# A change to a kernel

A Trainium2 kernel in Tile. Each change is traced through the code before it is run; then its result is given, and at the end why.

## The reference

~~~python
import numpy as np
import jax
import jax.numpy as jnp
def _softmax(x, axis=-1):
    return jax.nn.softmax(x, axis=axis)
def _gelu(x):
    return jax.nn.gelu(x, approximate=True)
def _silu(x):
    return jax.nn.silu(x)
def _sigmoid(x):
    return jax.nn.sigmoid(x)
def _layernorm(x, axis=-1, eps=1e-05):
    m = jnp.mean(x, axis=axis, keepdims=True)
    v = jnp.var(x, axis=axis, keepdims=True)
    return (x - m) / jnp.sqrt(v + eps)
def _scatter_add(tgt, idx, src, axis=0):
    return tgt.at[idx].add(src)
def _segment_sum(src, seg, n):
    return jax.ops.segment_sum(src, seg, n)
kernel_name = 'mk_adaln_ffn_d1_seqx_r4_4a0a41'
def setup_inputs(seed: int=0):
    np.random.seed(seed)
    _w = jnp.asarray
    def _rec_inputs():
        import jax
        import jax.numpy as jnp
        _rk = jax.random.key(seed)
        x = -7.109e-05 + 0.9999 * jax.random.normal(jax.random.fold_in(_rk, 1), (2, 1024, 256), jnp.float32)
        _lenS = 1024 - jax.random.randint(jax.random.fold_in(_rk, 7), (2,), 0, max(1, 1024 // 4) + 1, jnp.int32)
        _lenS2 = 1024 - jax.random.randint(jax.random.fold_in(_rk, 8), (2,), 0, max(1, 1024 // 4) + 1, jnp.int32)
        cond_1024 = 0.00191187 + 0.999416 * jax.random.normal(jax.random.fold_in(_rk, 11), (2, 256), jnp.float32)
        return (x, cond_1024)
    x, cond_1024 = _rec_inputs()
    def _L0_cond_setup():
        import jax, jax.numpy as jnp
        import numpy as np
        N, T, D, H = (64, 64, 256, 256)
        key = jax.random.key(seed)
        k1, k2, k3, k4 = jax.random.split(key, 4)
        x = jax.random.normal(k1, (N, T, D), dtype=jnp.float32)
        h0 = jax.random.normal(k2, (N, H), dtype=jnp.float32)
        Wx = jax.random.normal(k3, (D, H), dtype=jnp.float32) / jnp.sqrt(jnp.float32(D))
        Wh = jax.random.normal(k4, (H, H), dtype=jnp.float32) / jnp.sqrt(jnp.float32(H))
        b = jnp.zeros((H,), dtype=jnp.float32)
        return {'x': x, 'h0': h0, 'Wx': Wx, 'Wh': Wh, 'b': b}
    _L0_cond_all = _L0_cond_setup()
    _L0_cond_in = {k: v for k, v in _L0_cond_all.items() if k in ('Wx', 'Wh', 'b')}
    del _L0_cond_all
    def _L0_ffn_setup():
        import jax, jax.numpy as jnp
        import numpy as np
        B, S, H = (2, 512, 256)
        E, I, K = (8, 1024, 2)
        def _moe_forward(x, gate_w, wg, wu, wd):
            b, s, h = x.shape
            x_flat = x.reshape(-1, h)
            logits = x_flat @ gate_w.T
            top_v, top_i = jax.lax.top_k(logits, K)
            probs = jax.nn.softmax(top_v.astype(jnp.float32), axis=-1).astype(logits.dtype)
            one_hot = jax.nn.one_hot(top_i, E, dtype=probs.dtype)
            combine = jnp.einsum('tk,tke->et', probs, one_hot)
            def body(acc, ws):
                wge, wue, wde, we = ws
                hidden = jax.nn.silu(x_flat @ wge.T) * (x_flat @ wue.T)
                return (acc + we[:, None] * (hidden @ wde.T), None)
            out, _ = jax.lax.scan(body, jnp.zeros_like(x_flat), (wg, wu, wd, combine))
            return out.reshape(b, s, h)
        key = jax.random.key(seed)
        ks = jax.random.split(key, 5)
        scale_h = 1.0 / np.sqrt(H)
        scale_i = 1.0 / np.sqrt(I)
        x = jax.random.normal(ks[0], (B, S, H), dtype=jnp.float32)
        gate_w = jax.random.normal(ks[1], (E, H), dtype=jnp.float32) * scale_h
        wg = jax.random.normal(ks[2], (E, I, H), dtype=jnp.float32) * scale_h
        wu = jax.random.normal(ks[3], (E, I, H), dtype=jnp.float32) * scale_h
        wd = jax.random.normal(ks[4], (E, H, I), dtype=jnp.float32) * scale_i
        return {'x': x, 'gate_w': gate_w, 'wg': wg, 'wu': wu, 'wd': wd}
    _L0_ffn_all = _L0_ffn_setup()
    _L0_ffn_in = {k: v for k, v in _L0_ffn_all.items() if k in ('gate_w', 'wg', 'wu', 'wd')}
    del _L0_ffn_all
    return {'x': x, 'cond_1024': cond_1024, 'L0_cond_Wx': _L0_cond_in['Wx'], 'L0_cond_Wh': _L0_cond_in['Wh'], 'L0_cond_b': _L0_cond_in['b'], 'L0_ffn_gate_w': _L0_ffn_in['gate_w'], 'L0_ffn_wg': _L0_ffn_in['wg'], 'L0_ffn_wu': _L0_ffn_in['wu'], 'L0_ffn_wd': _L0_ffn_in['wd']}
def reference(x, cond_1024, L0_cond_Wx, L0_cond_Wh, L0_cond_b, L0_ffn_gate_w, L0_ffn_wg, L0_ffn_wu, L0_ffn_wd):
    import jax
    import jax.numpy as jnp
    def _L0_cond_ref(x, h0, Wx, Wh, b):
        import jax, jax.numpy as jnp
        import numpy as np
        N, T, D, H = (64, 64, 256, 256)
        xW = jnp.einsum('ntd,dh->nth', x, Wx) + b
        def step(prev_h, xw_t):
            next_h = jnp.tanh(xw_t + prev_h @ Wh)
            return (next_h, next_h)
        _, hs = jax.lax.scan(step, h0, jnp.swapaxes(xW, 0, 1))
        return jnp.swapaxes(hs, 0, 1)
    def _L0_ffn_ref(x, gate_w, wg, wu, wd):
        import jax, jax.numpy as jnp
        import numpy as np
        B, S, H = (2, 512, 256)
        E, I, K = (8, 1024, 2)
        def _moe_forward(x, gate_w, wg, wu, wd):
            b, s, h = x.shape
            x_flat = x.reshape(-1, h)
            logits = x_flat @ gate_w.T
            top_v, top_i = jax.lax.top_k(logits, K)
            probs = jax.nn.softmax(top_v.astype(jnp.float32), axis=-1).astype(logits.dtype)
            one_hot = jax.nn.one_hot(top_i, E, dtype=probs.dtype)
            combine = jnp.einsum('tk,tke->et', probs, one_hot)
            def body(acc, ws):
                wge, wue, wde, we = ws
                hidden = jax.nn.silu(x_flat @ wge.T) * (x_flat @ wue.T)
                return (acc + we[:, None] * (hidden @ wde.T), None)
            out, _ = jax.lax.scan(body, jnp.zeros_like(x_flat), (wg, wu, wd, combine))
            return out.reshape(b, s, h)
        return _moe_forward(x, gate_w, wg, wu, wd)
    x = x + _L0_ffn_ref(_L0_cond_ref(x, cond_1024, L0_cond_Wx, L0_cond_Wh, L0_cond_b), L0_ffn_gate_w, L0_ffn_wg, L0_ffn_wu, L0_ffn_wd)
    return x
_drawn_inputs = setup_inputs
def setup_inputs(seed=0):
    import zlib
    import numpy as np
    out = dict(_drawn_inputs(seed))
    spreads = {'L0_cond_b': (0.0, 0.1)}
    factors = {}
    for name, (base, spread) in spreads.items():
        noise = np.random.default_rng([zlib.crc32(name.encode()), seed]).standard_normal(out[name].shape)
        drawn = base * np.exp(spread * noise) if base else spread * noise
        out[name] = jnp.asarray(drawn.astype(out[name].dtype))
    for name, factor in factors.items():
        out[name] = (out[name] * factor).astype(out[name].dtype)
    return out
~~~

## The kernel

This version passes the check below. Parts that the changes do not touch are left out, as marked.

~~~python
import bisect
import heapq
from contextlib import ExitStack
import concourse.bass as bass
import concourse.tile as tile
from concourse import mybir
from concourse._compat import with_exitstack
F32 = mybir.dt.float32
F16 = mybir.dt.float16
I32 = mybir.dt.int32
U32 = mybir.dt.uint32
AF = mybir.ActivationFunctionType
ALU = mybir.AluOpType
AX = mybir.AxisListType
PSUM = bass.MemoryType.PSUM
DRAM = bass.MemoryType.DRAM
T, NB, D, E, I = 1024, 2, 256, 8, 1024
NTOK = T * NB
BLK = 128
CAP = NTOK
LROWS = E * CAP + BLK
PAD0 = NTOK
HROW = 256
REC = 8 + 12288
PIECES = [(0, 8 + 2048)] + [(8 + 2048 * j, 8 + 2048 * (j + 1)) for j in (1, 2, 3)] + [(8 + 8192 + 2048 * j, 8 + 8192 + 2048 * (j + 1)) for j in (0, 1)]
NWB = 5
EXP23 = float(1 << 23)
ROUNDS = [30] + [22] * 45 + [4]
FIRST_BLOCK_ROUND = 11
AHEAD = 0
FIRST = 16
KICK = 340
HALVES = 4
PRE = 1
def worst_pending(rounds, cap=BLK, n=E):
    s = [0] * (n + 1)
    def tidy(v):
        for k in range(2, n + 1):
            v[k] = min(v[k], int(v[k - 1] * k / (k - 1)))
        for k in range(n - 1, 0, -1):
            v[k] = min(v[k], v[k + 1])
    for f, nb in rounds:
        s = [0] + [s[k] + (f // 2 if k == 1 else f) for k in range(1, n + 1)]
        tidy(s)
        for _ in range(nb):
            m = [0] * (n + 1)
            for k in range(1, n + 1):
                a = s[k + 1] * k / (k + 1) if k < n else s[n] * (n - 1) / n
                m[k] = int(max(a, s[k] - cap, 0))
            s = m
            tidy(s)
    return s
def block_plan():
    per_round = [1 if FIRST_BLOCK_ROUND <= r < len(ROUNDS) - 1 else 0 for r in range(len(ROUNDS))]
    per_round[FIRST_BLOCK_ROUND] += AHEAD
    per_round[-2] += PRE
    s = worst_pending([(2 * NB * n, b) for n, b in zip(ROUNDS[:-1], per_round)])
    return per_round, [s[k] // k + NB * ROUNDS[-1] for k in range(1, E + 1)]
LAT = {"PE": 230, "ACT": 200, "DVE": 180, "POOL": 250, "SP": 100}
SELF = {"PE": 0, "ACT": 140, "DVE": 130, "POOL": 150, "SP": 0}
EDGE, EDGE_B = 700.0, 300.0
COLD, WARM = 750.0, 744.0
SLOT = 239.0
PAUSE = 7000.0
SLACK = 3000.0
BIG = 200000
QUEUED = 1500.0
RES = {
# ... lines 69 to 72 left out
class Task:
    __slots__ = ("eng", "dur", "fn", "preds", "succs", "prio", "ready", "start", "left", "dma", "fixed", "seq", "after")
class Plan:
    def __init__(self):
        self.tasks = []
        self.writer = {}
        self.readers = {}
    def add(self, eng, dur, fn, r=(), w=(), prio=9, dma=0, fixed=None, after=None):
        t = Task()
        t.eng, t.dur, t.fn, t.prio, t.dma, t.fixed, t.after = eng, dur, fn, prio, dma, fixed, after
        t.preds, t.succs, t.ready, t.start = {}, [], 0.0, None
        t.seq = len(self.tasks)
        for x in r:
            if x in self.writer:
                t.preds[self.writer[x].seq] = self.writer[x]
        for x in w:
            if x in self.writer:
                t.preds[self.writer[x].seq] = self.writer[x]
            for q in self.readers.get(x, ()):
                t.preds[q.seq] = q
        t.preds.pop(t.seq, None)
        for x in r:
            self.readers.setdefault(x, []).append(t)
        for x in w:
            self.writer[x] = t
            self.readers[x] = []
        self.tasks.append(t)
        return t
    def schedule(self, nsteps, kick=None, pauses=()):
        base = [0.0]
# ... lines 103 to 129 left out
        hw_free = [0.0]
        late = 0.0
        self.lates = []
        def free_end(t):
            return t.start + (t.dur * 1.92 if t.eng == "PE" and t.fixed is None and t.start < warm else t.dur)
        def edge(t, q):
            if (t.fixed is not None and q.fixed is not None) or t.start >= base[-1]:
                return 0.0
            return EDGE_B if t.prio >= 10 else EDGE
        def finish(t):
            nonlocal late
            if t.fixed is not None:
                late = max(late, t.ready - t.start)
                self.lates.append((t.ready - t.start, t))
            if t.dma:
                at = t.start + t.dur
                if t.eng == "SP":
                    at = hw_free[0] = max(hw_free[0] + 25.0, at) + 450.0
                dma_free[0] = max(at + 650.0, dma_free[0]) + 20.0 + t.dma / 360.0
                done = dma_free[0] + 950.0 + SLACK
            for q in t.succs:
                if t.dma:
                    at = done
                elif q.eng == t.eng:
                    at = free_end(t) + SELF[t.eng]
                else:
                    at = free_end(t) + LAT[t.eng] + edge(t, q)
                q.ready = max(q.ready, at)
                q.left -= 1
                if q.left == 0:
                    put(q)
        fixedq = []
        def put(q):
            if q.fixed is not None:
                heapq.heappush(fixedq, (base[q.fixed[0]] + q.fixed[1], q.seq, q))
            else:
                avail[q.eng].append(q)
        for t in self.tasks:
            t.left = len(t.preds)
# ... lines 169 to 173 left out
        done = 0
# ... lines 175 to 197 left out
        self.late = late
        self.end = max(t.start for t in self.tasks)
        return sorted(self.tasks, key=lambda t: (t.start, t.seq))
@with_exitstack
def rnn_moe_kernel(ctx: ExitStack, tc: tile.TileContext, xk, xtb, h0k, wx, wh, bias, gateT, wcat, out):
    nc = tc.nc
    ctx.enter_context(tc.manual_schedule(engines=None))
    cp = ctx.enter_context(tc.tile_pool(name="const", bufs=1))
    pp = ctx.enter_context(tc.tile_pool(name="psum", bufs=1, space=PSUM))
    dp = ctx.enter_context(tc.tile_pool(name="dram", bufs=1, space=DRAM))
    def sb(name, shape, dt=F32):
        return cp.tile([128] + list(shape), dt, name=name)
    def ps(name):
        return pp.tile([128, 512], F32, name=name)
    rec = dp.tile([E, 128, REC // 2], I32, name="rec")
    Ld = dp.tile([LROWS, 2], I32, name="Ld")
    Hd = dp.tile([NTOK + BLK, HROW], I32, name="Hd")
    XB = [ps(f"xb{i}") for i in range(3)]
    GU = [ps(f"gu{i}") for i in range(2)]
    YB, MR, MB = ps("yb"), ps("mr"), ps("mb")
    Wi = [sb(f"w{i}", [REC // 2], I32) for i in range(NWB)]
    W = [q.bitcast(F16) for q in Wi]
# ... lines 220 to 229 left out
    XQ = [(0, 1024), (1024, 2048), (2048, 3072), (3072, 3584), (3584, 4096)]
    def load_x(c0, c1):
        par, k, i0 = c0 // 2048, c0 // 1024 % 2, c0 % 1024
        nc.sync.dma_start(xall[:, c0:c1], xk[par, :, k].rearrange("p s b -> p (s b)")[:, i0 : i0 + c1 - c0])
# ... lines 234 to 257 left out
    def pow2(name, sq, n):
        a = sb(name + "_sq", [n])
        qi = sb(name + "_qi", [n], I32)
        q = sb(name + "_q", [n])
        return a, qi, q
    def scale_bits(o, q, mul, add):
        nc.vector.tensor_scalar(o, q, mul * EXP23, add * EXP23, ALU.mult, ALU.add)
    pid = sb("pid", [1])
# ... lines 266 to 268 left out
    iota8 = sb("iota8", [8])
    nc.vector.tensor_copy(iota8, iota8i)
    tie = sb("tie", [8])
# ... lines 272 to 278 left out
    padrow = sb("padrow", [1])
# ... lines 280 to 286 left out
    tailb = sb("tailb", [8])
    nc.vector.tensor_scalar(tailb, iota8, float(CAP), None, ALU.mult)
    headb = sb("headb", [8])
# ... lines 290 to 293 left out
    ttr = nc.vector.tensor_tensor_reduce
    def squares(e, src, col):
        w = src.shape[-1]
        if e == 0:
            nc.scalar.activation(junk32[0 : src.shape[0], 0:w], src, AF.Square, accum_out=acc[0 : src.shape[0], col : col + 1])
        else:
            ttr(junk32[0 : src.shape[0], 512 : 512 + w], src, src, 1.0, 0.0, ALU.mult, ALU.add, accum_out=acc[0 : src.shape[0], col : col + 1])
    squares(0, flat(wx32), 2)
    for q, (c0, c1) in enumerate(XQ):
# ... lines 303 to 330 left out
    zreg = nc.scalar.alloc_register("zscale")
    def split_x(f, src, c0, c1):
        d1, d2, sr = x1[f][:, :, c0:c1], x2[f][:, :, c0:c1], src[:, :, c0:c1]
        return (
            lambda: nc.scalar.activation(d1, sr, AF.Copy, scale=sx),
            lambda: nc.vector.scalar_tensor_tensor(d2, sr, sx, d1, ALU.mult, ALU.subtract),
        )
# ... lines 338 to 369 left out
    add = plan.add
# ... lines 371 to 378 left out
    def step_bank(t):
        f, s = bank_of[t]
        bank, res = (GU[t % 2], f"G{t % 2}") if t < 2 * FIRST else (XB[fbank[f]], f"xb{fbank[f]}")
        return bank.rearrange("p (m s b) -> p m s b", m=2, b=2)[:, :, s, :], res
    def fill_mm(xb, f, m, i, c0, c1, first):
        def go():
            lo, hi = m * 256 + c0, m * 256 + c1
# ... lines 386 to 393 left out
        return go
    def fill(f, t=0, done=0):
        par, s0, n = fills[f]
        fb = fbank[f]
        cuts = [done, 64, 128]
        cuts = [c for c in cuts if c <= n]
        gap = (2 * s0 - t - 8) / (14.0 * (len(cuts) - 1)) if s0 else 1.0
        if done:
            src, sr = xall5[:, par], [f"W2_{'d' if p >= 8 else 'g'}{p}{x}" for p in range(12) for x in ("", "l")] + ["W2_s"]
        else:
            src, sr = xs[f % 2], [f"xs{f % 2}"]
            add("SP", 60, lambda: nc.sync.dma_start(src[:, :, 0:n, :], xk[par, :, :, s0 : s0 + n, :]), w=sr, prio=0, dma=n * 2048)
        for c0, c1 in zip(cuts, cuts[1:]):
            fns = split_x(fb, src, c0, c1)
            add("ACT", 410, fns[0], r=sr, w=[f"x1{fb}_{c0 // 64}"], prio=0)
            add("DVE", 400, fns[1], r=sr + [f"x1{fb}_{c0 // 64}"], w=[f"x2{fb}_{c0 // 64}"], prio=0)
        i = 0
        for c0, c1 in zip(cuts, cuts[1:]):
            for m in range(2):
                for j in range(7):
                    rd = [f"x{2 if j > 4 else 1}{fb}_{c0 // 64}"] if j else []
                    add("PE", 56, fill_mm(XB[fb], f, m, j, 2 * c0, 2 * c1, i == 0), r=rd, w=[f"xb{fb}"], prio=0, after=t + int(i * gap))
                    i += 1
    def h0_mm(m, k):
        nc.tensor.matmul(step_bank(0)[0][:, m, :], whs[:, k, m * 128 : (m + 1) * 128], h032[:, k, :], start=m == 0 and k == 0, stop=False, skip_group_check=True)
# ... lines 419 to 425 left out
    hist = [(cp.tile([128, 2, n, 2], F16, name=f"h1_{r}"), cp.tile([128, 2, n, 2], F16, name=f"h2_{r}")) for r, n in enumerate(ROUNDS)]
# ... lines 427 to 431 left out
        def mms(part):
            if t == 0:
                return
            rp, jp = step_round[t - 1]
            a1, b1 = hist[rp]
            pairs = ((w1, a1), (w2, a1)) if part == 0 else ((w1, b1),)
            mm = [(wt, hv, jp, m, k) for wt, hv in pairs for m in range(2) for k in range(2)]
            for wt, hv, jp, m, k in mm:
                nc.tensor.matmul(z[:, m, :], wt[:, k, m * 128 : (m + 1) * 128], hv[:, k, jp, :], start=False, stop=True, skip_group_check=True)
# ... lines 441 to 445 left out
        add("DVE", 75, lambda: nc.vector.tensor_tensor(h2n, z, h1n, ALU.subtract), r=[f"z{t}", f"h1_{t}", xb], w=[f"h{t}"], fixed=(t + 1, 17.0))
# ... lines 447 to 452 left out
    def stage(e):
        return Wi[3 + e % 2].bitcast(F32)
    def prep(e):
        st, wb, p2 = stage(e), W[e % 3], e % 2
        sres, wres = f"W{3 + p2}", f"W{e % 3}"
        A = lambda n: f"{n}{p2}"
        for c in range(3):
            add("SP", 60, lambda c=c: nc.sync.dma_start(st[:, c * 2048 : (c + 1) * 2048], wcat[e, :, c * 2048 : (c + 1) * 2048]), w=[f"{sres}_{c}"], prio=3, dma=1 << 20)
        for p in range(12):
            src = st[:, p * 512 : (p + 1) * 512]
            res = f"{sres}_{p // 4}"
            if p % 3 == 0:
                add("DVE", 610, lambda src=src, p=p: nc.vector.tensor_tensor_reduce(junk[:, 0], src, src, 1.0, 0.0, ALU.mult, ALU.add, accum_out=qacc[:, p2, p : p + 1]), r=[res], w=[A("qacc") + f"_{p}", "junk0"], prio=3)
            else:
                add("ACT", 560, lambda src=src, p=p: nc.scalar.activation(junk[:, 1], src, AF.Square, accum_out=qacc[:, p2, p : p + 1]), r=[res], w=[A("qacc") + f"_{p}", "junk1"], prio=3)
        add("DVE", 90, lambda: nc.vector.tensor_reduce(q3[:, p2], qacc[:, p2].rearrange("p (a b) -> p a b", a=3), AX.X, ALU.add), r=[A("qacc") + f"_{p}" for p in range(12)], w=[A("q3")], prio=3)
        add("PE", 60, lambda: nc.tensor.matmul(MB[:, 0:3], onesf[:, 0:128], q3[:, p2], start=True, stop=True), r=[A("q3")], w=["MB"], prio=3)
        add("DVE", 80, lambda: nc.vector.tensor_copy(qe["a"][:, p2], MB[:, 0:3]), r=["MB"], w=[A("qea")], prio=3)
        add("DVE", 80, lambda: nc.vector.tensor_single_scalar(qe["i"][:, p2], qe["a"][:, p2].bitcast(I32), 24, ALU.logical_shift_right), r=[A("qea")], w=[A("qei")], prio=3)
        add("DVE", 80, lambda: nc.vector.tensor_copy(qe["f"][:, p2], qe["i"][:, p2]), r=[A("qei")], w=[A("qef")], prio=3)
        add("DVE", 80, lambda: scale_bits(qe["s"][:, p2], qe["f"][:, p2], -1.0, 204.0), r=[A("qef")], w=[A("qes")], prio=3)
        qf, qq = qe["f"], qo
        add("DVE", 80, lambda: scale_bits(qo[:, p2, 0:1], qf[:, p2, 0:1], 1.0, 50.0), r=[A("qef")], w=[A("qo0")], prio=3)
        add("DVE", 80, lambda: scale_bits(qo[:, p2, 1:2], qf[:, p2, 0:1], -1.0, 192.0), r=[A("qef")], w=[A("qo1")], prio=3)
        add("DVE", 80, lambda: nc.vector.tensor_reduce(qt[:, p2, 0:1], qf[:, p2], AX.X, ALU.add), r=[A("qef")], w=[A("qt0")], prio=3)
        for c, off in ((1, -81.0), (2, -92.0)):
            add("DVE", 80, lambda c=c, off=off: nc.vector.tensor_scalar(qt[:, p2, c : c + 1], qt[:, p2, 0:1], off, 1.0, ALU.add, ALU.max), r=[A("qt0")], w=[A(f"qt{c}")], prio=3)
            add("DVE", 80, lambda c=c: nc.vector.tensor_scalar(qo[:, p2, c + 1 : c + 2], qt[:, p2, c : c + 1], 254.0, EXP23, ALU.min, ALU.mult), r=[A(f"qt{c}")], w=[A(f"qo{c + 1}")], prio=3)
        add("DVE", 80, lambda: nc.vector.tensor_copy(Wi[e % 3][:, 0:4], qo[:, p2]), r=[A(f"qo{c}") for c in range(4)], w=[wres + "_s"], prio=3)
        for p in range(12):
            src = st[:, p * 512 : (p + 1) * 512]
            sc = qe["s"][:, p2, p // 4 : p // 4 + 1].bitcast(F32)
            if p < 8:
                gv = wb[:, 8:8200].rearrange("p (j t k h c) -> p t k h j c", j=4, t=2, k=2, h=2)
                ty, k, j0 = p // 4, (p % 4) // 2, (p % 2) * 2
                hi, lo = gv[:, ty, k, 0, j0 : j0 + 2, :], gv[:, ty, k, 1, j0 : j0 + 2, :]
            else:
                dv = wb[:, 8200:REC].rearrange("p (i h c) -> p i h c", h=2, c=256)
                i0 = (p - 8) * 2
                hi, lo = dv[:, i0 : i0 + 2, 0, :], dv[:, i0 : i0 + 2, 1, :]
            s_in = src.rearrange("p (i c) -> p i c", i=2)
            res, part = f"{sres}_{p // 4}", wres + ("_d" if p >= 8 else "_g")
            if p % 2:
                add("DVE", 340, lambda hi=hi, s_in=s_in, sc=sc: nc.vector.tensor_scalar(hi, s_in, sc, None, ALU.mult), r=[res, A("qes")], w=[f"{part}{p}"], prio=3)
            else:
                add("ACT", 560, lambda hi=hi, s_in=s_in, sc=sc: nc.scalar.activation(hi, s_in, AF.Copy, scale=sc), r=[res, A("qes")], w=[f"{part}{p}"], prio=3)
            add("DVE", 610, lambda hi=hi, lo=lo, s_in=s_in, sc=sc: nc.vector.scalar_tensor_tensor(lo, s_in, sc, hi, ALU.mult, ALU.subtract), r=[res, f"{part}{p}", A("qes")], w=[f"{part}{p}l"], prio=3)
        allr = [f"{wres}_{'d' if p >= 8 else 'g'}{p}{x}" for p in range(12) for x in ("", "l")] + [wres + "_s"]
        add("SP", 60, lambda: nc.sync.dma_start(rec[e], Wi[e % 3]), r=allr, w=[f"rec{e}"], prio=3, dma=REC * 256)
        for x in allr:
            plan.readers.setdefault(x, [])
    NR = 5
# ... lines 505 to 511 left out
    def routing(r):
        R = ROUNDS[r]
        n = NB * R
        m = 2 * n
        t0 = sum(ROUNDS[:r])
        v = r % NR
        B = rb[v]
        X = lambda s: f"{s}_r{v}"
        h1, h2 = hist[r]
        hk = lambda h, k: h[:, k].rearrange("p s b -> p (s b)")
        hd = B["hd"].rearrange("p (h c) -> p h c", h=2)[:, :, 0 : 2 * m].rearrange("p h (k c) -> p h k c", k=2)
        steps = [f"h{t}" for t in range(t0, t0 + R)]
        MRT = MR.bitcast(F16)
        PR = 1
        TT, TS = nc.vector.tensor_tensor, nc.vector.tensor_scalar
        for i in range(2):
            src = (h1, h2)[i].rearrange("p k s b -> p k (s b)").unsqueeze(2).to_broadcast([128, 2, 2, n])
            add("ACT", 270, lambda i=i, src=src: nc.scalar.copy(hd[:, i].rearrange("p k (d c) -> p k d c", d=2), src), r=steps, w=[X(f"hd{i}")], prio=PR)
        def logits():
            ops = [(0, g1), (0, g2), (1, g1)]
            for i, (hh, gg) in enumerate(ops):
                for k in range(2):
                    nc.tensor.matmul(MR[:m, 256:264], hd[:, hh, k], gg[:, k], start=i == 0 and k == 0, stop=i == 2 and k == 1, skip_group_check=True)
        add("PE", 170, logits, r=[X("hd0"), X("hd1"), "gate"], w=["MR"], prio=PR)
        for q in range(4):
            add("PE", 58, lambda q=q: nc.tensor.transpose(MRT[:n, q * 128 : (q + 1) * 128], hk((h1, h2)[q // 2], q % 2), ident), r=steps, w=["MR"], prio=PR)
        add("DVE", 80, lambda: nc.vector.tensor_copy(B["lg"][:m], MR[:m, 256:264]), r=["MR"], w=[X("lg")], prio=PR)
        add("ACT", 490, lambda: nc.scalar.copy(B["hrow"].bitcast(F16)[:n], MRT[:n, 0:512]), r=["MR"], w=[X("hrow")], prio=PR)
        add("DVE", 80, lambda: nc.vector.max(B["mx"][:m], B["lg"][:m]), r=[X("lg")], w=[X("mx")], prio=PR)
        add("DVE", 80, lambda: nc.vector.max_index(B["ix"][:m], B["mx"][:m], B["lg"][:m]), r=[X("lg"), X("mx")], w=[X("ix")], prio=PR)
        add("DVE", 80, lambda: TT(B["dd"][:m], B["mx"][:m, 1:2], B["mx"][:m, 0:1], ALU.subtract), r=[X("mx")], w=[X("dd")], prio=PR)
        add("DVE", 80, lambda: TT(B["df"][:m], B["ix"][:m, 1:2], B["ix"][:m, 0:1], ALU.subtract), r=[X("ix")], w=[X("df")], prio=PR)
        add("DVE", 135, lambda: nc.vector.scalar_tensor_tensor(B["sel"][:m], B["df"][:m], half[R][:m], B["ix"][:m, 0:1], ALU.mult, ALU.add), r=[X("ix"), X("df")], w=[X("sel")], prio=PR)
        add("DVE", 135, lambda: TS(B["oh"][:m], iota8[:m], B["sel"][:m], None, ALU.is_equal), r=[X("sel")], w=[X("oh")], prio=PR)
        def counts():
            nc.tensor.matmul(MR[:m, 264:272], tri[:m, :m], B["oh"][:m], start=True, stop=True)
            nc.tensor.matmul(MR[:, 272:280], onesh[:m, :], B["oh"][:m], start=True, stop=True)
        add("PE", 58, counts, r=[X("oh")], w=["MR"], prio=PR)
        add("ACT", 190, lambda: nc.scalar.activation(B["th"][:m], B["dd"][:m], AF.Tanh, scale=ghalf[:m]), r=[X("dd")], w=[X("th")], prio=PR)
        add("DVE", 80, lambda: TS(B["pair"][:m, 0:1], basep[R][:m], float(NB * t0), None, ALU.add), w=[X("pair0")], prio=PR)
        add("DVE", 135, lambda: TS(B["pair"].bitcast(F32)[:m, 1:2], B["th"][:m], sgn[R][:m], 0.5, ALU.mult, ALU.add), r=[X("th")], w=[X("pair1")], prio=PR)
        add("SP", 60, lambda: nc.sync.dma_start(Hd[NB * t0 : NB * t0 + n, :], B["hrow"][:n]), r=[X("hrow")], w=["Hd"], prio=PR, dma=n * HROW * 4)
        add("DVE", 80, lambda: TT(B["pos"][:m], MR[:m, 264:272], tailb[:m], ALU.add), r=["MR", "tailb"], w=[X("pos")], prio=PR)
        add("DVE", 80, lambda: TT(tailb, MR[:, 272:280], tailb, ALU.add), r=["MR"], w=["tailb"], prio=PR)
        add("DVE", 90, lambda: nc.vector.tensor_tensor_reduce(B["jk"][:m], B["oh"][:m], B["pos"][:m], 1.0, 0.0, ALU.mult, ALU.add, accum_out=B["a"][:m]), r=[X("oh"), X("pos")], w=[X("a"), X("jk")], prio=PR)
        add("DVE", 80, lambda: nc.vector.tensor_copy(B["ai"][:m], B["a"][:m]), r=[X("a")], w=[X("ai")], prio=PR)
        add("POOL", 1060, lambda: nc.gpsimd.indirect_dma_start(Ld, bass.IndirectOffsetOnAxis(B["ai"][:m, 0:1], 0), B["pair"][:m], None, bounds_check=LROWS - 1, oob_is_err=True), r=[X("ai"), X("pair0"), X("pair1")], w=["Ld"], prio=PR, dma=m * 512)
    ND = 5
    db = {}
    for v in range(ND):
        db[v] = dict(
            pend=sb(f"pend{v}", [8]), key=sb(f"key{v}", [8]), mx=sb(f"kmx{v}", [1]), oh=sb(f"boh{v}", [8]), npv=sb(f"npv{v}", [2]),
            dv=sb(f"dv{v}", [2]), di=sb(f"di{v}", [2], I32), jk=sb(f"bjk{v}", [3, 8]), mk=sb(f"mk{v}", [1]), lt=sb(f"lt{v}", [2], I32),
            idf=sb(f"idf{v}", [2]), ii=sb(f"ii{v}", [1], I32), xr=sb(f"xr{v}", [HROW], I32), py=sb(f"py{v}", [2]),
        )
    xT = [sb(f"xT{v}", [2, 2, 128], F16) for v in range(2)]
# ... lines 568 to 570 left out
    H2 = [sb(f"H2_{v}", [8, 128], F16) for v in range(2)]
    yt = [sb(f"yt{v}", [256]) for v in range(2)]
    yo = [sb(f"yo{v}", [256]) for v in range(2)]
    pend8, key8, top8 = sb("pend8", [8]), sb("key8", [8]), sb("top8", [8])
    ix8 = sb("ix8", [8], U32)
    ix8f = sb("ix8f", [8])
    def final_order():
        PR = 2
        add("DVE", 80, lambda: nc.vector.tensor_sub(pend8, tailb, headb), r=["tailb", "headb"], w=["pend8"], prio=PR)
        add("DVE", 80, lambda: nc.vector.scalar_tensor_tensor(key8, pend8, 8.0, tie, ALU.mult, ALU.add), r=["pend8"], w=["key8"], prio=PR)
        add("DVE", 80, lambda: nc.vector.max(top8, key8), r=["key8"], w=["top8"], prio=PR)
        add("DVE", 80, lambda: nc.vector.max_index(ix8, top8, key8), r=["key8", "top8"], w=["ix8"], prio=PR)
        add("DVE", 80, lambda: nc.vector.tensor_copy(ix8f, ix8), r=["ix8"], w=["ix8f"], prio=PR)
    def block(i, n, pos=None, w=BLK, off=0):
        v, u = i % ND, i % 2
        B = db[v]
        wb, wi, wr = W[n % NWB], Wi[n % NWB], f"W{n % NWB}"
        X = lambda s: f"{s}_b{v}"
        PR = 2
        TT, TS = nc.vector.tensor_tensor, nc.vector.tensor_scalar
        ttr = nc.vector.tensor_tensor_reduce
        oh = B["oh"]
        if pos is None:
            add("DVE", 80, lambda: TT(B["pend"], tailb, headb, ALU.subtract), r=["tailb", "headb"], w=[X("pend")], prio=PR)
            add("DVE", 80, lambda: nc.vector.scalar_tensor_tensor(B["key"], B["pend"], 8.0, tie, ALU.mult, ALU.add), r=[X("pend")], w=[X("key")], prio=PR)
            add("DVE", 80, lambda: nc.vector.tensor_reduce(B["mx"], B["key"], AX.X, ALU.max), r=[X("key")], w=[X("kmx")], prio=PR)
            add("DVE", 135, lambda: TS(B["oh"], B["key"], B["mx"], None, ALU.is_equal), r=[X("key"), X("kmx")], w=[X("boh")], prio=PR)
            add("DVE", 80, lambda: ttr(B["jk"][:, 2], oh, iota8, 1.0, 0.0, ALU.mult, ALU.add, accum_out=B["dv"][:, 1:2]), r=[X("boh")], w=[X("dv1"), X("jk2")], prio=PR)
        else:
            add("DVE", 135, lambda: TS(B["oh"], iota8, ix8f[:, pos : pos + 1], None, ALU.is_equal), r=["ix8f"], w=[X("boh")], prio=PR)
            add("DVE", 80, lambda: TT(B["pend"], tailb, headb, ALU.subtract), r=["tailb", "headb"], w=[X("pend")], prio=PR)
            add("DVE", 80, lambda: nc.vector.memset(B["dv"][:, 1:2], 0.0), w=[X("dv1")], prio=PR)
        add("DVE", 80, lambda: ttr(B["jk"][:, 0], oh, B["pend"], 1.0, 0.0, ALU.mult, ALU.add, accum_out=B["npv"][:, 0:1]), r=[X("boh"), X("pend")], w=[X("npv"), X("jk0")], prio=PR)
        if off:
            add("DVE", 80, lambda: TS(B["npv"][:, 0:1], B["npv"][:, 0:1], float(-off), 0.0, ALU.add, ALU.max), w=[X("npv")], prio=PR)
        add("DVE", 80, lambda: TS(B["npv"][:, 1:2], B["npv"][:, 0:1], float(w), None, ALU.min), r=[X("npv")], w=[X("npm")], prio=PR)
        add("DVE", 80, lambda: ttr(B["jk"][:, 1], oh, headb, 1.0, 0.0, ALU.mult, ALU.add, accum_out=B["dv"][:, 0:1]), r=[X("boh"), "headb"], w=[X("dv0"), X("jk1")], prio=PR)
        if off:
            add("DVE", 80, lambda: TS(B["dv"][:, 0:1], B["dv"][:, 0:1], float(off), None, ALU.add), w=[X("dv0")], prio=PR)
        if pos is None:
            add("DVE", 135, lambda: nc.vector.scalar_tensor_tensor(headb, oh, B["npv"][:, 1:2], headb, ALU.mult, ALU.add), r=[X("boh"), X("npm")], w=["headb"], prio=PR)
        add("DVE", 80, lambda: nc.vector.tensor_copy(B["di"], B["dv"]), r=[X("dv0"), X("dv1")], w=[X("di")], prio=PR)
        def load_list():
            off = nc.sync.value_load(B["di"][0:1, 0:1], min_val=0, max_val=LROWS - BLK)
            nc.sync.dma_start(B["lt"], Ld[bass.ds(off, BLK)])
        add("SP", 500, load_list, r=[X("di"), "Ld"], w=[X("lt")], prio=PR, dma=BLK * 256)
        ex = [None]
        ereg = (B["di"][0:1, 1:2], X("di")) if pos is None else (ix8[0:1, pos : pos + 1], "ix8")
        def expert():
            ex[0] = nc.sync.value_load(ereg[0], min_val=0, max_val=E - 1)
        if not off:
            add("SP", 330, expert, r=[ereg[1]], w=[X("ereg")], prio=PR)
        def wload(c0, c1):
            return lambda: nc.sync.dma_start(wi[:, c0:c1], rec[bass.ds(ex[0], 1), :, c0:c1].rearrange("o p c -> p (o c)"))
        allrec = [f"rec{q}" for q in range(E)]
        prevw = [f"{wr}_{'d' if p >= 8 else 'g'}{p}{x}" for p in range(12) for x in ("", "l")] + [wr + "_s"] + [f"{wr}_{c}" for c in range(3)]
        for q, (c0, c1) in enumerate(PIECES if not off else []):
            add("SP", 60, wload(c0 // 2, c1 // 2), r=[X("ereg")] + allrec, w=[f"{wr}p{q}"] + (prevw if n < NWB else []), prio=PR, dma=(c1 - c0) * 256)
        scal = wi.bitcast(F32)[:, 0:4]
        add("DVE", 135, lambda: TS(B["mk"], pid, B["npv"][:, 1:2], None, ALU.is_lt), r=[X("npm")], w=[X("mk")], prio=PR)
        add("DVE", 80, lambda: TT(B["idf"][:, 0:1], B["lt"][:, 0:1], padrow, ALU.subtract), r=[X("lt")], w=[X("idf0")], prio=PR)
        add("DVE", 135, lambda: nc.vector.scalar_tensor_tensor(B["idf"][:, 1:2], B["idf"][:, 0:1], B["mk"], padrow, ALU.mult, ALU.add), r=[X("idf0"), X("mk")], w=[X("idf1")], prio=PR)
        add("DVE", 80, lambda: nc.vector.tensor_copy(B["ii"], B["idf"][:, 1:2]), r=[X("idf1")], w=[X("ii")], prio=PR)
        add("POOL", 1060, lambda: nc.gpsimd.indirect_dma_start(B["xr"][:w], None, Hd, bass.IndirectOffsetOnAxis(B["ii"][:w, 0:1], 0), bounds_check=NTOK + BLK - 1, oob_is_err=True), r=[X("ii"), "Hd"], w=[X("xr")], prio=PR, dma=w * HROW * 4)
        MBT = MB.bitcast(F16)
        pe = w / 2.4 + 2.7
        for q in range(4):
            add("PE", pe, lambda q=q: nc.tensor.transpose(MBT[:, q * 128 : q * 128 + w], B["xr"].bitcast(F16)[:w, q * 128 : (q + 1) * 128], ident[:w, :w]), r=[X("xr")], w=["MB"], prio=PR)
        add("ACT", 190 + w * 4 / 1.2 * 0.7, lambda: nc.scalar.copy(xT[u].rearrange("p a k c -> p (a k) c")[:, :, :w], MBT[:, 0:512].rearrange("p (a c) -> p a c", a=4)[:, :, :w]), r=["MB"], w=[f"xT{u}"], prio=PR)
        add("DVE", 135, lambda: TS(B["py"], scal[:, 2:4], B["lt"].bitcast(F32)[:, 1:2], None, ALU.mult), r=[X("lt"), wr + "p0"], w=[X("py")], prio=PR)
        two = lambda q: q.rearrange("p (a c) -> p a c", a=2)[:, :, :w]
        act, dve = 150 + 2 * w / 1.2, 75 + 2 * w / 0.96
        PB = 10 + i
        for j in range(4):
            gu = GU[j % 2]
            gr = f"G{j % 2}"
            mms = [(ty, b2, k, hw, hx) for ty in range(2) for b2 in range(2) for k in range(2) for hw, hx in ((0, 0), (0, 1), (1, 0))]
            nh = HALVES if w == BLK else 0
            pieces = [(q, 0, w) for q in mms[: len(mms) - nh]] + [(q, c, c + 64) for q in mms[len(mms) - nh :] for c in (0, 64)]
            parts = []
            for n, ((ty, b2, k, hw, hx), t0, t1) in enumerate(pieces):
                col = ty * 256 + b2 * 128
                c0 = 8 + j * 2048 + ty * 1024 + k * 512 + hw * 256 + b2 * 128
                def go(col=col, c0=c0, hx=hx, k=k, st=n == 0, gu=gu, t0=t0, t1=t1):
                    nc.tensor.matmul(gu[:, col + t0 : col + t1], wb[:, c0 : c0 + 128], xT[u][:, hx, k, t0:t1], start=st, stop=False, skip_group_check=True)
                parts.append(f"{gr}_{n}")
                add("PE", pe if t1 - t0 == w else 29, go, r=[f"{wr}p{j}", f"xT{u}"] + ([gr] if n else []), w=[parts[-1]] if n else [gr, parts[-1]], prio=PB)
            jj = (4 * i + j) % 2
            j3 = (4 * i + j) % 3
            add("ACT", act, lambda gu=gu, jj=jj: nc.scalar.activation(two(sil[jj]), two(gu[:, 0:256]), AF.Silu, scale=scal[:, 0:1]), r=parts + [wr + "p0"], w=[f"sil{jj}"], prio=PB)
            add("DVE", dve + 60, lambda gu=gu, jj=jj, j3=j3: nc.vector.scalar_tensor_tensor(two(hL[j3]), two(gu[:, 256:512]), scal[:, 1:2], two(sil[jj]), ALU.mult, ALU.mult), r=parts + [f"sil{jj}", wr + "p0"], w=[f"hL{j3}"], prio=PB)
# ... lines 662 to 664 left out
            add("DVE", dve, lambda hv1=hv1, hv2=hv2, j3=j3: nc.vector.scalar_tensor_tensor(hv2, hv1, -2048.0, two(hL[j3]), ALU.mult, ALU.add), r=[f"hL{j3}", f"H1_{u}_{j}"], w=[f"H2_{u}_{j}"], prio=PB)
        st = [True]
        for j in range(4):
            for b2 in range(2):
                ib = 2 * j + b2
                c0 = 8200 + ib * 512
                for hh, dl, yo0 in ((0, 0, 0), (0, 256, 0), (1, 0, 256)):
                    src = (H1, H2)[hh]
                    def go(src=src, ib=ib, c0=c0 + dl, yo0=yo0, s=st[0]):
                        nc.tensor.matmul(YB[:w, yo0 : yo0 + 256], src[u][:, ib, :w], wb[:, c0 : c0 + 256], start=s, stop=False, skip_group_check=True)
                    add("PE", 110, go, r=[f"H{hh + 1}_{u}_{j}", f"{wr}p{4 + j // 2}"], w=["YB"], prio=PB)
                    st[0] = False
        add("DVE", 400, lambda: TS(yt[u][:w], YB[:w, 0:256], B["py"][:w, 0:1], None, ALU.mult), r=["YB", X("py")], w=[f"yt{u}"], prio=PB)
        add("DVE", 400, lambda: nc.vector.scalar_tensor_tensor(yo[u][:w], YB[:w, 256:512], B["py"][:w, 1:2], yt[u][:w], ALU.mult, ALU.add), r=["YB", X("py"), f"yt{u}"], w=[f"yo{u}"], prio=PB)
        add("POOL", 1060, lambda: nc.gpsimd.indirect_dma_start(out, bass.IndirectOffsetOnAxis(B["ii"][:w, 0:1], 0), yo[u][:w], None, bounds_check=NTOK + BLK - 1, oob_is_err=True, compute_op=ALU.add), r=[X("ii"), f"yo{u}"], w=["out"], prio=PB, dma=w * 2048)
    per_round, widths = block_plan()
    for dur, fn in (
        (80, lambda: scale_bits(sg[:, 0:1], q5[:, 3:4], -1.0, 204.0)),
        (80, lambda: scale_bits(sg[:, 1:2], q5[:, 3:4], 1.0, 50.0)),
# ... lines 684 to 691 left out
    fill(1, 0, FIRST)
    for e in range(E):
        prep(e)
    nblk = 0
    t = 0
    last_step = {}
    prev_user = {f: max(q for q in range(f) if fbank[q] == fbank[f]) for f in range(3, len(fills))}
    for tt, (f, s) in bank_of.items():
        last_step[f] = max(last_step.get(f, 0), tt)
    for r, n in enumerate(ROUNDS):
        for _ in range(n):
            while next_fill < len(fills) and (next_fill < 3 or t > last_step[prev_user[next_fill]]):
                fill(next_fill, t)
                next_fill += 1
            step(t)
            t += 1
        routing(r)
        for _ in range(per_round[r]):
            block(nblk, nblk)
            nblk += 1
        if r == len(ROUNDS) - 2:
            final_order()
    nw = nblk
    for pos, w in enumerate(widths):
        parts = -(-w // BLK)
        sub = -(-w // parts)
        for q in range(parts):
            block(nblk, nw, pos, sub, q * sub)
            nblk += 1
        nw += 1
    order = plan.schedule(T, KICK)
    for q in order:
        q.fn()
def kernel(x, cond_1024, L0_cond_Wx, L0_cond_Wh, L0_cond_b, L0_ffn_gate_w, L0_ffn_wg, L0_ffn_wu, L0_ffn_wd):
    import numpy as np
    import concourse.bacc as bacc
    from concourse.bass_utils import run_bass_kernel_spmd as run
    arrays = layouts(np, x, cond_1024, L0_cond_Wx, L0_cond_Wh, L0_cond_b, L0_ffn_gate_w, L0_ffn_wg, L0_ffn_wu, L0_ffn_wd)
    nc = bacc.Bacc("TRN2", target_bir_lowering=False, num_devices=1)
    args = [nc.dram_tensor(n, a.shape, mybir.dt.from_np(a.dtype), kind="ExternalInput").ap() for n, a in arrays.items()]
    args.append(nc.dram_tensor("out_dram", (NTOK + BLK, D), F32, kind="ExternalOutput").ap())
    with tile.TileContext(nc) as tc:
        rnn_moe_kernel(tc, *args)
    got = run(nc, [arrays], core_ids=[0]).results[0]["out_dram"]
    return np.ascontiguousarray(got[:NTOK].reshape(T, NB, D).swapaxes(0, 1))
def layouts(np, x, h0, wx, wh, b, gate, wg, wu, wd):
    c = np.ascontiguousarray
# ... lines 739 to 753 left out
~~~

## The check

Each version is built for the chip and then run in the instruction-level simulator with its race detector on. The run must end, and the outputs must be finite and agree with the reference within bounds. A version can fail by a data race, a semaphore race, a deadlock, NaN or inf, wrong values, a read of memory that it has not written, or a refusal by the build. The simulator fills memory that was never written with NaN and refuses most reads of bytes that still belong to an earlier tile. Tile gives a tile its slot at its first write; tiles of one tag take their slots in the order in which the code first writes them, while other ready work may be reordered; a deadlock over slots is found when the kernel is built.

## Change 1, to the kernel above

~~~diff
--- before.py
+++ after.py
@@ -32,6 +32,8 @@
 KICK = 340
 HALVES = 4
 PRE = 1
+EARLY = 2
+NEARLY = 0
 def worst_pending(rounds, cap=BLK, n=E):
     s = [0] * (n + 1)
     def tidy(v):
@@ -54,15 +56,18 @@
     per_round = [1 if FIRST_BLOCK_ROUND <= r < len(ROUNDS) - 1 else 0 for r in range(len(ROUNDS))]
     per_round[FIRST_BLOCK_ROUND] += AHEAD
     per_round[-2] += PRE
-    s = worst_pending([(2 * NB * n, b) for n, b in zip(ROUNDS[:-1], per_round)])
-    return per_round, [s[k] // k + NB * ROUNDS[-1] for k in range(1, E + 1)]
+    def left(n):
+        return worst_pending([(2 * NB * q, b) for q, b in zip(ROUNDS[:n], per_round)])
+    a, b = left(len(ROUNDS) - EARLY), left(len(ROUNDS) - 1)
+    early = [a[k] // k + NB * sum(ROUNDS[-EARLY:]) for k in range(E - NEARLY + 1, E + 1)]
+    return per_round, early, [b[k] // k + NB * ROUNDS[-1] for k in range(1, E - NEARLY + 1)]
 LAT = {"PE": 230, "ACT": 200, "DVE": 180, "POOL": 250, "SP": 100}
 SELF = {"PE": 0, "ACT": 140, "DVE": 130, "POOL": 150, "SP": 0}
 EDGE, EDGE_B = 700.0, 300.0
 COLD, WARM = 750.0, 744.0
 SLOT = 239.0
 PAUSE = 7000.0
-SLACK = 3000.0
+SLACK, SLACK_T = 3000.0, 500.0
 BIG = 200000
 QUEUED = 1500.0
 RES = {
@@ -146,7 +151,7 @@
                 if t.eng == "SP":
                     at = hw_free[0] = max(hw_free[0] + 25.0, at) + 450.0
                 dma_free[0] = max(at + 650.0, dma_free[0]) + 20.0 + t.dma / 360.0
-                done = dma_free[0] + 950.0 + SLACK
+                done = dma_free[0] + 950.0 + (SLACK if at < base[-1] else SLACK_T)
             for q in t.succs:
                 if t.dma:
                     at = done
@@ -571,73 +576,75 @@
     H2 = [sb(f"H2_{v}", [8, 128], F16) for v in range(2)]
     yt = [sb(f"yt{v}", [256]) for v in range(2)]
     yo = [sb(f"yo{v}", [256]) for v in range(2)]
-    pend8, key8, top8 = sb("pend8", [8]), sb("key8", [8]), sb("top8", [8])
-    ix8 = sb("ix8", [8], U32)
-    ix8f = sb("ix8f", [8])
-    def final_order():
+    order_t = [(sb(f"okey{q}", [8]), sb(f"otop{q}", [8]), sb(f"oix{q}", [8], U32), sb(f"oixf{q}", [8])) for q in range(2)]
+    early_mask = sb("early_mask", [8])
+    def final_order(q):
+        key, top, ix, ixf = order_t[q]
         PR = 2
-        add("DVE", 80, lambda: nc.vector.tensor_sub(pend8, tailb, headb), r=["tailb", "headb"], w=["pend8"], prio=PR)
-        add("DVE", 80, lambda: nc.vector.scalar_tensor_tensor(key8, pend8, 8.0, tie, ALU.mult, ALU.add), r=["pend8"], w=["key8"], prio=PR)
-        add("DVE", 80, lambda: nc.vector.max(top8, key8), r=["key8"], w=["top8"], prio=PR)
-        add("DVE", 80, lambda: nc.vector.max_index(ix8, top8, key8), r=["key8", "top8"], w=["ix8"], prio=PR)
-        add("DVE", 80, lambda: nc.vector.tensor_copy(ix8f, ix8), r=["ix8"], w=["ix8f"], prio=PR)
-    def block(i, n, pos=None, w=BLK, off=0):
+        res = f"order{q}"
+        add("DVE", 80, lambda: nc.vector.tensor_sub(key, tailb, headb), r=["tailb", "headb"], w=[res], prio=PR)
+        add("DVE", 80, lambda: nc.vector.scalar_tensor_tensor(key, key, 8.0, tie, ALU.mult, ALU.add), w=[res], prio=PR)
+        if q and NEARLY:
+            add("DVE", 80, lambda: nc.vector.scalar_tensor_tensor(key, early_mask, -1e6, key, ALU.mult, ALU.add), r=["early_mask"], w=[res], prio=PR)
+        add("DVE", 80, lambda: nc.vector.max(top, key), w=[res], prio=PR)
+        add("DVE", 80, lambda: nc.vector.max_index(ix, top, key), w=[res], prio=PR)
+        add("DVE", 80, lambda: nc.vector.tensor_copy(ixf, ix), w=[res], prio=PR)
+        if not q:
+            add("DVE", 135, lambda: nc.vector.tensor_scalar(early_mask, key, top[:, E - NEARLY : E - NEARLY + 1], None, ALU.is_le), r=[res], w=["early_mask"], prio=PR)
+    def weights(n, ap, res):
+        wi, wr = Wi[n % NWB], f"W{n % NWB}"
+        ex = [None]
+        def expert():
+            ex[0] = nc.sync.value_load(ap, min_val=0, max_val=E - 1)
+        def wload(c0, c1):
+            return lambda: nc.sync.dma_start(wi[:, c0:c1], rec[bass.ds(ex[0], 1), :, c0:c1].rearrange("o p c -> p (o c)"))
+        add("SP", 330, expert, r=[res], w=[f"ereg{n}"], prio=2)
+        allrec = [f"rec{q}" for q in range(E)]
+        prevw = [f"{wr}_{'d' if p >= 8 else 'g'}{p}{x}" for p in range(12) for x in ("", "l")] + [wr + "_s"] + [f"{wr}_{c}" for c in range(3)]
+        for q, (c0, c1) in enumerate(PIECES):
+            add("SP", 60, wload(c0 // 2, c1 // 2), r=[f"ereg{n}"] + allrec, w=[f"{wr}p{q}"] + (prevw if n < NWB else []), prio=2, dma=(c1 - c0) * 256)
+    def block(i, n, pick=None, w=BLK, off=0):
         v, u = i % ND, i % 2
         B = db[v]
         wb, wi, wr = W[n % NWB], Wi[n % NWB], f"W{n % NWB}"
         X = lambda s: f"{s}_b{v}"
-        PR = 2
+        PR = 2 if pick is None else 7 + i
         TT, TS = nc.vector.tensor_tensor, nc.vector.tensor_scalar
         ttr = nc.vector.tensor_tensor_reduce
         oh = B["oh"]
-        if pos is None:
+        if pick is None:
             add("DVE", 80, lambda: TT(B["pend"], tailb, headb, ALU.subtract), r=["tailb", "headb"], w=[X("pend")], prio=PR)
             add("DVE", 80, lambda: nc.vector.scalar_tensor_tensor(B["key"], B["pend"], 8.0, tie, ALU.mult, ALU.add), r=[X("pend")], w=[X("key")], prio=PR)
             add("DVE", 80, lambda: nc.vector.tensor_reduce(B["mx"], B["key"], AX.X, ALU.max), r=[X("key")], w=[X("kmx")], prio=PR)
             add("DVE", 135, lambda: TS(B["oh"], B["key"], B["mx"], None, ALU.is_equal), r=[X("key"), X("kmx")], w=[X("boh")], prio=PR)
             add("DVE", 80, lambda: ttr(B["jk"][:, 2], oh, iota8, 1.0, 0.0, ALU.mult, ALU.add, accum_out=B["dv"][:, 1:2]), r=[X("boh")], w=[X("dv1"), X("jk2")], prio=PR)
+            add("DVE", 80, lambda: nc.vector.tensor_copy(B["di"][:, 1:2], B["dv"][:, 1:2]), r=[X("dv1")], w=[X("di1")], prio=PR)
+            weights(n, B["di"][0:1, 1:2], X("di1"))
         else:
-            add("DVE", 135, lambda: TS(B["oh"], iota8, ix8f[:, pos : pos + 1], None, ALU.is_equal), r=["ix8f"], w=[X("boh")], prio=PR)
+            which, pos = pick
+            add("DVE", 135, lambda: TS(B["oh"], iota8, order_t[which][3][:, pos : pos + 1], None, ALU.is_equal), r=[f"order{which}"], w=[X("boh")], prio=PR)
             add("DVE", 80, lambda: TT(B["pend"], tailb, headb, ALU.subtract), r=["tailb", "headb"], w=[X("pend")], prio=PR)
-            add("DVE", 80, lambda: nc.vector.memset(B["dv"][:, 1:2], 0.0), w=[X("dv1")], prio=PR)
+        add("DVE", 80, lambda: ttr(B["jk"][:, 1], oh, headb, 1.0, 0.0, ALU.mult, ALU.add, accum_out=B["dv"][:, 0:1]), r=[X("boh"), "headb"], w=[X("dv0"), X("jk1")], prio=PR)
+        add("DVE", 135, lambda: TS(B["di"][:, 0:1], pid, B["dv"][:, 0:1], float(off), ALU.add, ALU.add), r=[X("dv0")], w=[X("di0")], prio=PR)
         add("DVE", 80, lambda: ttr(B["jk"][:, 0], oh, B["pend"], 1.0, 0.0, ALU.mult, ALU.add, accum_out=B["npv"][:, 0:1]), r=[X("boh"), X("pend")], w=[X("npv"), X("jk0")], prio=PR)
         if off:
             add("DVE", 80, lambda: TS(B["npv"][:, 0:1], B["npv"][:, 0:1], float(-off), 0.0, ALU.add, ALU.max), w=[X("npv")], prio=PR)
         add("DVE", 80, lambda: TS(B["npv"][:, 1:2], B["npv"][:, 0:1], float(w), None, ALU.min), r=[X("npv")], w=[X("npm")], prio=PR)
-        add("DVE", 80, lambda: ttr(B["jk"][:, 1], oh, headb, 1.0, 0.0, ALU.mult, ALU.add, accum_out=B["dv"][:, 0:1]), r=[X("boh"), "headb"], w=[X("dv0"), X("jk1")], prio=PR)
-        if off:
-            add("DVE", 80, lambda: TS(B["dv"][:, 0:1], B["dv"][:, 0:1], float(off), None, ALU.add), w=[X("dv0")], prio=PR)
-        if pos is None:
+        if pick is None:
             add("DVE", 135, lambda: nc.vector.scalar_tensor_tensor(headb, oh, B["npv"][:, 1:2], headb, ALU.mult, ALU.add), r=[X("boh"), X("npm")], w=["headb"], prio=PR)
-        add("DVE", 80, lambda: nc.vector.tensor_copy(B["di"], B["dv"]), r=[X("dv0"), X("dv1")], w=[X("di")], prio=PR)
-        def load_list():
-            off = nc.sync.value_load(B["di"][0:1, 0:1], min_val=0, max_val=LROWS - BLK)
-            nc.sync.dma_start(B["lt"], Ld[bass.ds(off, BLK)])
-        add("SP", 500, load_list, r=[X("di"), "Ld"], w=[X("lt")], prio=PR, dma=BLK * 256)
-        ex = [None]
-        ereg = (B["di"][0:1, 1:2], X("di")) if pos is None else (ix8[0:1, pos : pos + 1], "ix8")
-        def expert():
-            ex[0] = nc.sync.value_load(ereg[0], min_val=0, max_val=E - 1)
-        if not off:
-            add("SP", 330, expert, r=[ereg[1]], w=[X("ereg")], prio=PR)
-        def wload(c0, c1):
-            return lambda: nc.sync.dma_start(wi[:, c0:c1], rec[bass.ds(ex[0], 1), :, c0:c1].rearrange("o p c -> p (o c)"))
-        allrec = [f"rec{q}" for q in range(E)]
-        prevw = [f"{wr}_{'d' if p >= 8 else 'g'}{p}{x}" for p in range(12) for x in ("", "l")] + [wr + "_s"] + [f"{wr}_{c}" for c in range(3)]
-        for q, (c0, c1) in enumerate(PIECES if not off else []):
-            add("SP", 60, wload(c0 // 2, c1 // 2), r=[X("ereg")] + allrec, w=[f"{wr}p{q}"] + (prevw if n < NWB else []), prio=PR, dma=(c1 - c0) * 256)
+        add("POOL", 1060, lambda: nc.gpsimd.indirect_dma_start(B["lt"][:w], None, Ld, bass.IndirectOffsetOnAxis(B["di"][:w, 0:1], 0), bounds_check=LROWS - 1, oob_is_err=True), r=[X("di0"), "Ld"], w=[X("lt")], prio=PR, dma=BLK * 512)
         scal = wi.bitcast(F32)[:, 0:4]
         add("DVE", 135, lambda: TS(B["mk"], pid, B["npv"][:, 1:2], None, ALU.is_lt), r=[X("npm")], w=[X("mk")], prio=PR)
-        add("DVE", 80, lambda: TT(B["idf"][:, 0:1], B["lt"][:, 0:1], padrow, ALU.subtract), r=[X("lt")], w=[X("idf0")], prio=PR)
-        add("DVE", 135, lambda: nc.vector.scalar_tensor_tensor(B["idf"][:, 1:2], B["idf"][:, 0:1], B["mk"], padrow, ALU.mult, ALU.add), r=[X("idf0"), X("mk")], w=[X("idf1")], prio=PR)
-        add("DVE", 80, lambda: nc.vector.tensor_copy(B["ii"], B["idf"][:, 1:2]), r=[X("idf1")], w=[X("ii")], prio=PR)
+        add("DVE", 80, lambda: TT(B["idf"][:w, 0:1], B["lt"][:w, 0:1], padrow[:w], ALU.subtract), r=[X("lt")], w=[X("idf0")], prio=PR)
+        add("DVE", 135, lambda: nc.vector.scalar_tensor_tensor(B["idf"][:w, 1:2], B["idf"][:w, 0:1], B["mk"][:w], padrow[:w], ALU.mult, ALU.add), r=[X("idf0"), X("mk")], w=[X("idf1")], prio=PR)
+        add("DVE", 80, lambda: nc.vector.tensor_copy(B["ii"][:w], B["idf"][:w, 1:2]), r=[X("idf1")], w=[X("ii")], prio=PR)
         add("POOL", 1060, lambda: nc.gpsimd.indirect_dma_start(B["xr"][:w], None, Hd, bass.IndirectOffsetOnAxis(B["ii"][:w, 0:1], 0), bounds_check=NTOK + BLK - 1, oob_is_err=True), r=[X("ii"), "Hd"], w=[X("xr")], prio=PR, dma=w * HROW * 4)
         MBT = MB.bitcast(F16)
         pe = w / 2.4 + 2.7
         for q in range(4):
             add("PE", pe, lambda q=q: nc.tensor.transpose(MBT[:, q * 128 : q * 128 + w], B["xr"].bitcast(F16)[:w, q * 128 : (q + 1) * 128], ident[:w, :w]), r=[X("xr")], w=["MB"], prio=PR)
         add("ACT", 190 + w * 4 / 1.2 * 0.7, lambda: nc.scalar.copy(xT[u].rearrange("p a k c -> p (a k) c")[:, :, :w], MBT[:, 0:512].rearrange("p (a c) -> p a c", a=4)[:, :, :w]), r=["MB"], w=[f"xT{u}"], prio=PR)
-        add("DVE", 135, lambda: TS(B["py"], scal[:, 2:4], B["lt"].bitcast(F32)[:, 1:2], None, ALU.mult), r=[X("lt"), wr + "p0"], w=[X("py")], prio=PR)
+        add("DVE", 135, lambda: TS(B["py"][:w], scal[:w, 2:4], B["lt"].bitcast(F32)[:w, 1:2], None, ALU.mult), r=[X("lt"), wr + "p0"], w=[X("py")], prio=PR)
         two = lambda q: q.rearrange("p (a c) -> p a c", a=2)[:, :, :w]
         act, dve = 150 + 2 * w / 1.2, 75 + 2 * w / 0.96
         PB = 10 + i
@@ -677,7 +684,7 @@
         add("DVE", 400, lambda: TS(yt[u][:w], YB[:w, 0:256], B["py"][:w, 0:1], None, ALU.mult), r=["YB", X("py")], w=[f"yt{u}"], prio=PB)
         add("DVE", 400, lambda: nc.vector.scalar_tensor_tensor(yo[u][:w], YB[:w, 256:512], B["py"][:w, 1:2], yt[u][:w], ALU.mult, ALU.add), r=["YB", X("py"), f"yt{u}"], w=[f"yo{u}"], prio=PB)
         add("POOL", 1060, lambda: nc.gpsimd.indirect_dma_start(out, bass.IndirectOffsetOnAxis(B["ii"][:w, 0:1], 0), yo[u][:w], None, bounds_check=NTOK + BLK - 1, oob_is_err=True, compute_op=ALU.add), r=[X("ii"), f"yo{u}"], w=["out"], prio=PB, dma=w * 2048)
-    per_round, widths = block_plan()
+    per_round, early, late = block_plan()
     for dur, fn in (
         (80, lambda: scale_bits(sg[:, 0:1], q5[:, 3:4], -1.0, 204.0)),
         (80, lambda: scale_bits(sg[:, 1:2], q5[:, 3:4], 1.0, 50.0)),
@@ -692,7 +699,7 @@
     fill(1, 0, FIRST)
     for e in range(E):
         prep(e)
-    nblk = 0
+    nblk = nw = 0
     t = 0
     last_step = {}
     prev_user = {f: max(q for q in range(f) if fbank[q] == fbank[f]) for f in range(3, len(fills))}
@@ -707,18 +714,28 @@
             t += 1
         routing(r)
         for _ in range(per_round[r]):
-            block(nblk, nblk)
+            block(nblk, nw)
             nblk += 1
+            nw += 1
+        if NEARLY and r == len(ROUNDS) - EARLY - 1:
+            final_order(0)
+            first_early = nw
+            for q in range(NEARLY):
+                weights(nw, order_t[0][2][0:1, E - NEARLY + q : E - NEARLY + q + 1], "order0")
+                nw += 1
         if r == len(ROUNDS) - 2:
-            final_order()
-    nw = nblk
-    for pos, w in enumerate(widths):
+            final_order(1)
+    final = [] if not NEARLY else [((0, E - NEARLY + q), w, first_early + q) for q, w in enumerate(early)]
+    for q, w in enumerate(late):
+        weights(nw, order_t[1][2][0:1, q : q + 1], "order1")
+        final.append(((1, q), w, nw))
+        nw += 1
+    for pick, w, n in final:
         parts = -(-w // BLK)
         sub = -(-w // parts)
         for q in range(parts):
-            block(nblk, nw, pos, sub, q * sub)
+            block(nblk, n, pick, sub, q * sub)
             nblk += 1
-        nw += 1
     order = plan.schedule(T, KICK)
     for q in order:
         q.fn()
~~~

### Trace

1. The hunks in order.
   - Constants: `EARLY = 2` and `NEARLY = 0` are added.
   - `block_plan` now returns `per_round`, `early` and a late width list.
   - `SLACK_T` is added. It only changes the planner's estimate of DMA completion after `base[-1]`.
   - `final_order(q)` works on `okey`, `otop`, `oix` and `oixf`, two sets of [128, 8], plus `early_mask`.
   - `weights(n, ap, res)` is split out of `block`. It does the value_load and the six DMAs into `Wi[n % NWB]`.
   - In `block`, the list load changes from an SP slice DMA of `Ld` to a POOL gather into `lt[:w]`, indexed by `di[:w, 0:1]`. `idf`, `ii` and `py` are narrowed to `:w`. The priority becomes `7 + i` for final blocks.
   - In the driver, `nw` counts weight loads. Every final `weights` call is made in one loop, and every final `block` call in a later loop.

2. `block_plan` with NEARLY = 0. `left(45)` and `left(46)` slice `ROUNDS`, which has 47 entries. `early` runs over `range(9, 9)` and is empty. `late` runs over `range(1, 9)`, giving 8 widths from `left(46)`, the same input as the old `ROUNDS[:-1]`. The widths are unchanged.

3. `final_order`: only `final_order(1)` is added, at r = 45, because the other call sits under `if NEARLY`. `top[:, 8:9]` would be out of range, but its lambda is created only when `not q`. `early_mask` and set 0 are never written and never read, since `NEARLY` is 0. In set 1 the chain subtract, multiply-add, max, max_index, copy all names `order1` in `w`. Each `add` takes the previous writer as a predecessor, so the sequence is held. `tie` is a constant from setup. This closes.

4. Is the new index right? `TS(B["di"][:, 0:1], pid, B["dv"][:, 0:1], float(off), ALU.add, ALU.add)` gives pid + head + off, written as int32. Values stay near 16384, exact in fp32. Partition p holds head + off + p, the row the old contiguous load put there. `dv0` is computed from `headb` before the `headb` update is added, and that update writes `headb` while the `dv0` task is its reader, so the old head is used. Rows at or past the tail are in the range the old 128-row load also covered, and `mk` turns them into `padrow`. Bounds are `LROWS - 1`, with a BLK margin after the last expert. The initialisation of `Ld` is among omitted lines.

5. Who writes what is read beyond `w`? `lt[:w]` is gathered. `idf`, `ii` and `py` are written for `:w` and read for `:w` by the `xr` gather, the scaling and the scatter. In these tiles no partition past w is touched. POOL issues the indirect DMA, and the Trainium skill's DMA page assigns indirect transfers to GPSIMD. `X("di0")` is written by DVE before the gather, and its later overwrite waits for the reader in `readers`. This closes.

6. Ordering of `Ld`: the gather has `"Ld"` in `r`, and routing's scatter has `"Ld"` in `w`. The plan keeps the add order both ways, and the tile accesses carry the semaphores. No new unordered pair appears.

7. The expert register in ordinary blocks: `di[:, 1:2]` is copied from `dv1`, then `weights(n, B["di"][0:1, 1:2], X("di1"))` reads it. Block 0 has n = 0, slot 0, with `prevw` added because n < 5. Block 5 has n = 5, slot 0: its weights tasks are added after block 0's matmuls, which read `W0p0` to `W0p5`. They are in `readers`, so the overwrite waits. Block 35 has n = 35, slot 0, and works the same way. The loop is sound.

8. Now the final loads. `per_round` has a 1 for rounds 11 to 45, which is 35, plus `PRE = 1` on round 45, so 36 blocks and `nw = 36` after the rounds. The loop `for q, w in enumerate(late): weights(nw, ...)` runs 8 times:
   - q = 0: n = 36, slot 1
   - q = 1: n = 37, slot 2
   - q = 2: n = 38, slot 3
   - q = 3: n = 39, slot 4
   - q = 4: n = 40, slot 0
   - q = 5: n = 41, slot 1
   - q = 6: n = 42, slot 2
   - q = 7: n = 43, slot 3

   With `NWB = 5`, three slots are written twice.

9. Does anything between n = 36 and n = 41 read slot 1? The blocks are added only in the following loop, `for pick, w, n in final:`. When `weights(41)` is added, `writer["W1p0"]` is the task from `weights(36)`, and the readers belong to block 31. So 41 follows 36 by WAW and waits for no matmul of pick (1, 0).

10. What does `block(36, 36, (1, 0), ...)` then read? It has `wr = "W1"`, and its PE tasks take `r=[f"{wr}p{j}", ...]`. In `Plan.add`, a read takes `self.writer[x]`, which is now the task of `weights(41)`. The block's matmuls are therefore scheduled after the load of the expert at order position 5. `q.fn()` issues instructions in that schedule, and the tile dependencies follow that issue order. The result is an ordered, race-free read of the wrong bytes. `scal` from piece 0 also belongs to expert position 5.

11. The same holds for positions 1 and 2, which use the weights of positions 6 and 7. Positions 3 to 7 are correct. In the old code the load sat inside `block`, so n + 5 was added after the users of n.

12. Might those picks be empty? `order1` sorts by pending count, so positions 0 to 2 hold the largest queues. Each round adds 2 * 2 * 22 = 88 assignments over 8 experts and drains at most one expert's 128. After round 45 several experts still hold tens of entries, and the last 4 steps add 16 more. Dozens of tokens go through these blocks and are accumulated into `out`.

13. Size of the error: a tanh state near 0.6, silu times up near 0.2 and a gate weight near 0.5 give contributions on the order of 0.1 per element. A different expert's output is unrelated, so the difference is of the same order, far above fp16-split rounding. All values stay finite, because the slot holds a complete valid record.

14. Other failures met earlier? Registers: each `value_load` on SP may be live beside its siblings, and the printed lines show no limit. SBUF growth is a few hundred bytes per partition. No wait cycle arises: the weight loads depend on `order1`, `rec`, older loads and older blocks only, and the final blocks depend on the loads. The partly omitted `block` and `schedule` lines do not re-add a weight load, which `weights` prints in full.

15. Weighing: the overwritten slots 1, 2 and 3 follow from the add order on every schedule. The gather, masks and order chain close. The forecast is a run that ends, finite, with outputs wrong for tokens in the three fullest final queues.

Verdict before the run: it gives wrong values (chance of passing: 4 in 100).

### Result

The version gave wrong values.

~~~text
output 0 (2, 1024, 256): relative error 5.468e-02 (under 2e-2 is asked for); farthest at (0, 1003, 165): 0.18587994575500488 for -0.984265923500061
~~~

## Trying a fix

Steps 8 to 11 found it: loads 41 to 43 are planned before blocks of 36 to 38 and take slots 1 to 3. Element (0, 1003, 165) belongs to round 45, steps 998 to 1019, whose tokens may still be queued; error 5.468e-02 fits wrong experts.

~~~diff
--- before.py
+++ after.py
@@ -728,8 +728,9 @@
     final = [] if not NEARLY else [((0, E - NEARLY + q), w, first_early + q) for q, w in enumerate(early)]
     for q, w in enumerate(late):
-        weights(nw, order_t[1][2][0:1, q : q + 1], "order1")
         final.append(((1, q), w, nw))
         nw += 1
     for pick, w, n in final:
+        if pick[0]:
+            weights(n, order_t[1][2][0:1, pick[1] : pick[1] + 1], "order1")
         parts = -(-w // BLK)
         sub = -(-w // parts)
~~~

Each late `weights` call now comes just before the blocks of its own pick. Load 41 therefore finds block 36's matmuls and scalar reads among the readers of slot 1 and waits for them, and block 36 takes load 36 as its writer. All parts of one pick still share one load. No tile is added, and the predecessors stay earlier in the add order, so no cycle arises. A second value fault hidden by this one is the remaining risk. Chance of passing: 90 in 100.

The patched version passed the check.

The run confirms that the new add order yields values within the bound; it does not tell which block made the printed point, and the patched version was not run on a chip. The patch cures the fault. Loads 41 to 43 now wait for the readers of loads 36 to 38, which eight loads into five slots require; loads 36 to 40 keep the predecessors that they had. With `NEARLY` at 4 or more, the early loads before round 45's two blocks would repeat the slip.

## Why change 1 failed

The deciding rule is in `Plan.add`: a reader depends on the latest `self.writer[x]` in `add` order, and a new writer waits for that writer and for the readers added since it, but not for readers added later. A chip running this issued program would compute with the same wrong records; not run.

The trace in hindsight. The forecast before the run of change 1 was right. Steps 8 to 10 decided it, by recounting the slots and applying `Plan.add` to a late reader, and the patched version's pass bears them out.

Step 9's "the readers belong to block 31" is false: adding `weights(36)` sets `self.readers[x] = []`, so the list is empty when load 41 is added; the write-after-write finding stands. Step 12's "drains at most one expert's 128" is false for round 45, which has two blocks. Step 14's "a few hundred bytes" is false: nine [8] tiles are declared where five were, 4 x 32 = 128 bytes per partition more.

Step 13 was a guess: "on the order of 0.1" against a farthest difference of 1.170. Step 4 left the initialisation of `Ld` open.

To carry over. When loads into rotating buffers are moved out of a loop ahead of their users in a planner that binds each read to the latest added writer, count the loads against the buffers: here eight loads for five slots replaced three records before their readers were added.
